# A change to a kernel

A Trainium2 kernel in raw Bass. Each change is traced through the code before it is run; then its result is given, and at the end why.

## The inputs

From the reference program:

~~~python
kernel_name = 'mk_decoder_postln_d2_seqx_r4_27cb67'
~~~

The reference program's inputs, by name, type and shape:

~~~text
x: float32 [2, 1024, 256]
ctx_1024: float32 [2, 77, 256]
mask_BxS2_ik0: int32 [2, 77]
mask_Bx1x1xS2_ff1: float32 [2, 1, 1, 77]
L0_attn_W_in: float32 [256, 256]
L0_attn_W_router: float32 [4, 256]
L0_attn_W_kv: float32 [256, 256]
L0_attn_W_beta: float32 [128, 256]
L0_attn_b_beta: float32 [4, 32]
L0_attn_W_q: float32 [32, 256]
L0_attn_W_out: float32 [256, 32]
L0_xattn_Wq: float32 [256, 256]
L0_xattn_bq: float32 [256]
L0_xattn_Wk: float32 [256, 256]
L0_xattn_bk: float32 [256]
L0_xattn_Wv: float32 [256, 256]
L0_xattn_bv: float32 [256]
L0_xattn_Wo: float32 [256, 256]
L0_xattn_bo: float32 [256]
L0_ffn_proj: float32 [256, 16]
L0_ffn_C1: float32 [16, 128]
L0_ffn_Win1: float32 [257, 128]
L0_ffn_Wout1: float32 [1024, 128]
L0_ffn_C2: float32 [16, 128]
L0_ffn_Win2: float32 [1025, 128]
L0_ffn_Wout2: float32 [256, 128]
L1_attn_W_qkv: float32 [256, 3072]
L1_attn_W_out: float32 [1024, 256]
L1_xattn_wq: float32 [256, 256]
L1_xattn_bq: float32 [256]
L1_xattn_wk: float32 [256, 256]
L1_xattn_bk: float32 [256]
L1_xattn_wv: float32 [256, 256]
L1_xattn_bv: float32 [256]
L1_xattn_wo: float32 [256, 256]
L1_xattn_bo: float32 [256]
L1_ffn_w_gate: float32 [704, 256]
L1_ffn_w_up: float32 [704, 256]
L1_ffn_w_down: float32 [256, 704]
~~~

## The kernel

This version passes the check below. Parts that the changes do not touch are left out, as marked.

~~~python
import concourse.bass as bass
from concourse import mybir
from contextlib import ExitStack
F32 = mybir.dt.float32
BF16 = mybir.dt.bfloat16
I32 = mybir.dt.int32
ALU = mybir.AluOpType
ACT = mybir.ActivationFunctionType
AX = mybir.AxisListType
P = 128
B, T, D = 2, 1024, 256
KT = D // P
NB, NS = 4, 32
GT = 256
NG = T // GT
GN = B * GT
# ... lines 17 to 19 left out
GCH = GT // CH
# ... lines 21 to 40 left out
def wait_apart(eng, passed, sem, value):
    value = eng.compute_val(value)
    eng.wait_ge(*passed)
    eng.wait_ge(sem, value)
class Links:
# ... lines 46 to 57 left out
class Room:
# ... lines 59 to 61 left out
    def sb(self, name, shape, dt=F32):
        return self.ctx.enter_context(self.nc.sbuf_tensor(f"{self.stage}_{name}", shape, dt))
    def ps(self, name, shape):
        return self.ctx.enter_context(self.nc.psum_tensor(f"{self.stage}_{name}", shape, F32))
    def sem(self, name):
        self.sems.append(self.ctx.enter_context(self.nc.semaphore(f"{self.stage}_{name}")))
# ... lines 68 to 110 left out
class StepsIn:
    STORED = 16 * (1 + B * NB + 1)
    PER_LOAD = 16 * (NB + 1)
    def __init__(self, room, k_rows, coef_rows):
# ... lines 115 to 117 left out
        self.gate = room.sb("gate", [P, 2, GT, B])
        self.loaded = [room.sem("in_loaded0"), room.sem("in_loaded1")]
        self.stored = [room.sem("rows_stored0"), room.sem("rows_stored1")]
    def load(self, sp, c):
        h = c % 2
        for n in range(NB):
            sp.dma_start(self.keys[n * NS:(n + 1) * NS, h, :, :, :].rearrange("p b s j -> p b (s j)"),
                         self.k_rows[n, :, bass.ts(c, CH), :].rearrange("b s j -> b (s j)").partition_broadcast(NS))\
              .then_inc(self.loaded[h], 16)
        sp.dma_start(self.cbuf[:, h, :, :, :].rearrange("p k b s -> p (k b s)"), self.coef_rows[c, :, :]).then_inc(self.loaded[h], 16)
def project(nc, ident, shift, corner, qmask, xT, w_inT, w_krT, w_q4T, w_vT, w_betaT, b_beta, k_rows, coef_rows, gate_rows,
            w_last, qbd, steps_in):
    NKR = P + NB
    with ExitStack() as ctx:
# ... lines 132 to 135 left out
        xin, xp = sb("xin", [P, KT, B, GT]), sb("xp", [P, KT, GN])
        ebeta, inv = sb("ebeta", [P, GN]), sb("inv", [P, GN])
        coef2, krow2, gate2 = steps_in.coef, steps_in.krow, steps_in.gate
        wsh = sb("wsh", [P, B, GT + 1])
# ... lines 140 to 150 left out
        loaded, x_loaded, stored = sem("loaded"), sem("x_loaded"), steps_in.stored
# ... lines 152 to 163 left out
        def _(sp):
# ... lines 165 to 167 left out
            def load(g):
                for k in range(KT):
                    sp.dma_start(xin[:, k, :, :], xT[k * P:(k + 1) * P, :, bass.ts(g, GT)]).then_inc(x_loaded, 16)
            def store(g):
                done = stored[g % 2]
                sp.wait_ge(rows_ready, g + 1)
                for b in range(B):
                    for n in range(NB):
                        sp.dma_start(k_rows[n, b, bass.ts(g, GT), :].rearrange("(j p) c -> p j c", p=P),
                                     krow2[:, g % 2, 2 * b:2 * b + 2, n, :]).then_inc(done, 16)
                sp.wait_ge(gate_ready, g + 1)
                sp.dma_start(gate_rows[:, bass.ts(g, GT), :], gate2[:, g % 2, :, :]).then_inc(done, 16)
                sp.wait_ge(feat_ready, g + 1)
                sp.dma_start(coef_rows[bass.ts(g, GCH), :, :].rearrange("c p f -> p c f"),
                             coef2[:, g % 2, :, :, :, :].rearrange("p c k b s -> p c (k b s)")).then_inc(done, 16)
            load(0)
            for g in range(NG):
                if g < NG - 1:
                    sp.wait_ge(in_ready, g + 1)
                    load(g + 1)
                if g == 2:
                    sp.wait_ge(stored[0], steps_in.STORED)
                    for c in range(2):
                        steps_in.load(sp, c)
                store(g)
        @block.tensor
        def _(pe):
# ... lines 195 to 204 left out
            for g in range(NG):
                pe.wait_ge(xp_ready, (g + 1) * KT)
                for w, to, ready in ((wbeta, 3, beta_ready), (wv, 2, v_ready)):
# ... lines 208 to 211 left out
                    mm.then_inc(ready, 1)
# ... lines 213 to 222 left out
                if g < NG - 1:
# ... lines 224 to 237 left out
        def _(act):
# ... lines 239 to 245 left out
            for g in range(NG):
# ... lines 247 to 255 left out
                if g < NG - 1:
                    take_in(g + 1)
                act.wait_ge(spread, g + 1)
                if g >= 2:
                    act.wait_ge(stored[g % 2], steps_in.STORED)
# ... lines 261 to 263 left out
        def _(dve):
# ... lines 265 to 276 left out
            for g in range(NG):
# ... lines 278 to 286 left out
                for b in range(B):
                    ins = dve.tensor_tensor(
                        qbd[:, g * GN:(g + 1) * GN].rearrange("p (t s b) -> p t s b", s=2, b=B)[:, :, :, b],
                        bank[0][:, b * GT:(b + 1) * GT].rearrange("p (t s) -> p t s", s=2),
                        bcast(qmask[:, :].rearrange("p (s b) -> p s b", b=B)[:, :, b], 1, GT // 2), ALU.mult)
# ... lines 292 to 323 left out
                if g >= 2:
                    dve.wait_ge(stored[g % 2], steps_in.STORED)
# ... lines 326 to 343 left out
                link(dve.tensor_copy(wsh[:, :, 1:GT + 1], bank[6][:, :].rearrange("p (b t) -> p b t", b=B)))
                link(dve.tensor_copy(steps(WPREV), wsh[:, :, 0:GT].rearrange("p b (c s) -> p b c s", c=GCH)))
                link(dve.tensor_copy(wsh[:, :, 0], wsh[:, :, GT]))
                dve.tensor_copy(w_last[:, :], wsh[:, :, GT]).then_inc(feat_ready, 1)
                link.close()
def in_turns(*chains):
    chains = list(chains)
    while chains:
        chains = [c for c in chains if next(c, chains) is not chains]
class Chain:
    TILES = GT // P
# ... lines 355 to 362 left out
CTILES = Chain.TILES
class ChainLinks(Links):
# ... lines 365 to 373 left out
class Norm:
    LINKS = 3
    def __init__(self, ch, name, src, x, y_ready, half, free=None, bank=3):
        self.ch, self.src, self.x, self.y_ready, self.half, self.free, self.bank = ch, src, x, y_ready, half, free, bank
        self.stats = ch.sb(name + "_stats", [P, CTILES, 6])
        self.mv, self.rstd, self.var = ch.sb(name + "_mv", [P, CTILES, 2]), ch.sb(name + "_rstd", [P, CTILES]), ch.sb(name + "_var", [P, CTILES])
        self.var_ready, self.rstd_ready, self.ready, self.links = (
            ch.sem(name + "_var_ready"), ch.sem(name + "_rstd_ready"), ch.sem(name + "_ready"), ch.sem(name + "_links"))
    def dve(self, dve, g):
        link = ChainLinks(dve, self.links, self.LINKS, g)
        if self.free:
            yield
            dve.wait_ge(self.free, g * 16 + 16)
        yield
        dve.wait_ge(self.y_ready, g + 1)
        for j in range(CTILES):
            ins = dve.tensor_tensor(self.x[:, j, :], self.src[:, j, :], self.ch.y(j, self.bank), ALU.add)
        yield from link(ins)
        for j in range(CTILES):
            ins = dve.bn_stats(self.stats[:, j, :], self.x[:, j, :])
        yield from link(ins, (self.y_ready, 1))
        for j in range(CTILES):
            ins = dve.bn_aggr(self.mv[:, j, :], self.stats[:, j, :])
        yield from link(ins)
        dve.tensor_scalar(self.var[:, :], self.mv[:, :, 1], LN_EPS, None, ALU.add).then_inc(self.var_ready, 1)
        yield
        dve.wait_ge(self.rstd_ready, g + 1)
        for j in range(CTILES):
            ins = dve.tensor_scalar(self.x[:, j, :], self.x[:, j, :], self.mv[:, j, 0:1], self.rstd[:, j:j + 1],
                                    ALU.subtract, ALU.mult)
        ins.then_inc(self.ready, 1)
        link.close()
    def pool(self, pool, g):
        yield
        pool.wait_ge(self.var_ready, g + 1)
        pool.tensor_tensor(self.rstd[:, :], self.var[:, :], self.half[:, 0:CTILES], ALU.pow).then_inc(self.rstd_ready, 1)
class Flip:
    def __init__(self, ch, name, x, x_ready, xT, ident, stride=0):
        self.ch, self.x, self.x_ready, self.xT, self.ident, self.stride = ch, x, x_ready, xT, ident, stride
        self.flipped, self.ready = ch.sem(name + "_flipped"), ch.sem(name + "_ready")
    def pe(self, pe, g):
        yield
        pe.wait_ge(self.x_ready, g + 1)
        for k in range(KT):
            for j in range(CTILES):
                mm = pe.transpose(self.ch.banks[2][:, k * GT + j * P:k * GT + (j + 1) * P], self.x[:, j, k * P:(k + 1) * P], self.ident[:, :])
        mm.then_inc(self.flipped, 1)
    def act(self, act, g):
        yield
        act.wait_ge(self.flipped, g + 1)
        to = self.xT[:, :, bass.ts(g, GT)] if self.stride else self.xT[:, :, :]
        act.activation(to, self.ch.banks[2][:, :].rearrange("p (k t) -> p k t", k=KT), ACT.Copy).then_inc(self.ready, 1)
class ContextWeights:
    LOADS = 16 * 11
    def __init__(self, room, name, keep_masked, banks, ident, ones, blockmask, headmask):
# ... lines 429 to 436 left out
        self.bias3, self.onesb = sb("bias3", [P, B, S2], BF16), sb("onesb", [P, GT], BF16)
# ... lines 438 to 445 left out
    def load(self, sp, wq, wk, wv, wo, bq, bk, bv, bo, ctxT, mask):
        for i, w in enumerate((wq, wk, wv, wo)):
            sp.dma_start(self.w[:, i, :, :], w.rearrange("(k p) c -> p k c", p=P)).then_inc(self.loaded, 16)
        for i, b in enumerate((bq, bk)):
            sp.dma_start(self.bqk[:, i, :], b).then_inc(self.loaded, 16)
        for i, b in enumerate((bv, bo)):
            sp.dma_start(self.bvo[:, i, :], b.rearrange("(o c) -> o c", o=1)).then_inc(self.loaded, 16)
        for k in range(KT):
            sp.dma_start(self.ctxT[:, k, :, :], ctxT[k * P:(k + 1) * P, :, :]).then_inc(self.loaded, 16)
        to = self.mask[:, :, :].bitcast(I32) if not self.keep_masked else self.mask[:, :, :]
        sp.dma_start(to, mask.partition_broadcast(P)).then_inc(self.loaded, 16)
# ... lines 457 to 511 left out
class CrossAttention:
    BANK_HEADS = ((0, 6), (6, 12), (12, 16))
    def __init__(self, ch, w):
        self.ch, self.w = ch, w
        sb, sem = (lambda n, s, dt=F32: ch.sb("xa_" + n, s, dt)), (lambda n: ch.sem("xa_" + n))
        self.q, self.qb, self.prob = sb("q", [P, KT, GT]), sb("qb", [P, KT, GT], BF16), sb("prob", [S2, KT, QUADS, 2, GT])
        self.top, self.wide_top, self.topT = sb("top", [P, CTILES, H]), sb("wide_top", [P, CTILES, P]), sb("topT", [P, GT])
        self.rden, self.aT = sb("rden", [P, KT, GT]), sb("aT", [P, KT, GT])
# ... lines 520 to 523 left out
    def pe(self, pe, g, xT, x_flipped):
# ... lines 525 to 527 left out
        for f in range(KT):
            for k in range(KT):
                mm = pe.matmul(banks[3][:, f * GT:(f + 1) * GT], w.w[:, 0, k, f * P:(f + 1) * P], xT[:, k, :], start=(k == 0), stop=(k == KT - 1))
# ... lines 531 to 551 left out
        for f in range(KT):
# ... lines 553 to 557 left out
            for e in range(2):
                for c in range(QUADS):
                    rows = slice(c * QUAD, c * QUAD + 3)
                    pe.matmul(banks[c][0:S2, e * GT:(e + 1) * GT], w.bias3[rows, b, :], w.onesb[rows, :], start=True, stop=False)
                for c in range(QUADS):
                    rows = slice(c * QUAD, (c + 1) * QUAD)
                    pe.matmul(banks[c][0:S2, e * GT:(e + 1) * GT], w.keys[rows, f, b, e, :], self.q[rows, f, :], start=False, stop=False)
                for c in range(QUADS):
                    rows = slice(c * QUAD, (c + 1) * QUAD)
                    mm = pe.matmul(banks[c][0:S2, e * GT:(e + 1) * GT], w.minus[rows, 2 * f + e, :], self.topT[rows, :], start=False, stop=True)
# ... lines 568 to 570 left out
        for f in range(KT):
            for bank, of in ((0, lambda c, e: w.vals[:, f, b, c, e, :]), (1, lambda c, e: w.headmask[0:S2, e, 0:QUAD])):
                for e in range(2):
                    for c in range(QUADS):
                        mm = pe.matmul(banks[bank][c * QUAD:(c + 1) * QUAD, f * GT:(f + 1) * GT], of(c, e), self.prob[:, f, c, e, :],
# ... lines 576 to 584 left out
    def act(self, act, g):
        w, banks = self.w, self.ch.banks
        yield
        act.wait_ge(self.q_made, g + 1)
        for to in (self.qb, self.q):
            for f in range(KT):
                ins = act.activation(to[:, f, :], banks[3][:, f * GT:(f + 1) * GT], ACT.Identity, bias=w.bqk[:, 0, f:f + 1])
        ins.then_inc(self.q_ready, 1)
        yield
        act.wait_ge(self.top_made, g + 1)
        act.activation(self.topT[:, :], banks[3][:, 0:GT], ACT.Copy).then_inc(self.topT_ready, 1)
        for f in range(KT):
            yield
            act.wait_ge(self.s_ready, g * KT + (f + 1))
            for c in range(QUADS):
                act.activation(self.prob[:, f, c, :, :].rearrange("s e t -> s (e t)"), banks[c][0:S2, :], ACT.Exp, scale=HD ** -0.5)\
                   .then_inc(self.p_ready, 1)
    LINKS = 1 + 1
    def dve(self, dve, g):
        link = ChainLinks(dve, self.links, self.LINKS, g)
        banks = self.ch.banks
        for j in range(CTILES):
            yield
            dve.wait_ge(self.r_ready, g * CTILES + (j + 1))
            for bank, (h0, h1) in zip(banks, self.BANK_HEADS):
                ins = dve.tensor_reduce(self.top[:, j, h0:h1], bank[:, 0:(h1 - h0) * S2].rearrange("p (h s) -> p h s", h=h1 - h0), AX.X, ALU.max)
            if j < CTILES - 1:
                ins.then_inc(self.r_taken, 1)
            else:
                yield from link(ins)
        for j in range(CTILES):
            ins = dve.tensor_copy(self.wide_top[:, j, :].rearrange("p (c r) -> p c r", c=QUADS)[:, :, 0:2 * KT].rearrange("p c (f e) -> p f c e", f=KT),
                                  self.top[:, j, :].rearrange("p (f c e) -> p f c e", f=KT, c=QUADS))
        ins.then_inc(self.top_ready, 1)
        yield
        dve.wait_ge(self.a_made, g + 1)
        yield from link(dve.reciprocal(self.rden[:, :, :].rearrange("p f t -> p (f t)"), banks[1][:, :]))
        dve.tensor_tensor(self.aT[:, :, :].rearrange("p f t -> p (f t)"), banks[0][:, :], self.rden[:, :, :].rearrange("p f t -> p (f t)"), ALU.mult)\
           .then_inc(self.a_ready, 1)
        link.close()
class EntmaxWeights:
# ... lines 626 to 634 left out
    def load(self, sp, proj, c1, win1, wout1T, c2, win2, wout2T):
        def go(to, src):
            sp.dma_start(to, src).then_inc(self.loaded, 16)
        go(self.proj[:, :, :], proj.rearrange("(k p) c -> p k c", p=P))
        go(self.c[:, 0, :], c1)
        go(self.c[:, 1, :], c2)
        go(self.w1[:, :, :], win1[0:D, :].rearrange("(k p) c -> p k c", p=P))
        go(self.b1[:, :], win1[D:D + 1, :].rearrange("o r -> r o"))
        go(self.o1[:, :], wout1T)
        go(self.w2[:, :, :], win2[0:O1, :].rearrange("(k p) c -> p k c", p=P))
        go(self.b2[:, :], win2[O1:O1 + 1, :].rearrange("o r -> r o"))
        go(self.o2[:, :], wout2T)
# ... lines 647 to 654 left out
class Beside:
    def __init__(self, *parts):
        self.parts, self.at = list(parts), None
    def until(self, step):
        while self.parts:
            base, part = self.parts[0]
            if self.at is None:
                self.at = base + next(part)
            if self.at > step:
                return
            slot = next(part, None)
            self.at = None if slot is None else base + slot
            if slot is None:
                self.parts.pop(0)
class StepLinks:
# ... lines 670 to 676 left out
class StepNorm:
    def __init__(self, room, name, x, y, y_ready, half):
# ... lines 679 to 681 left out
        self.var_ready, self.rstd_ready, self.low_ready, self.ready = (
            room.sem(name + "_var_ready"), room.sem(name + "_rstd_ready"), room.sem(name + "_low_ready"), room.sem(name + "_ready"))
    def dve(self, dve, i, link, at):
        yield at
        dve.wait_ge(self.y_ready, i + 1)
        dve.bn_stats(self.stats[:, 0, :], self.y[0])
        yield at + 0.5
        ins = dve.bn_stats(self.stats[:, 1, :], self.y[1])
        yield from link(ins, at + 1)
        dve.bn_aggr(self.mv[:, 0, :], self.stats[:, 0, :])
        yield at + 1.5
        ins = dve.bn_aggr(self.mv[:, 1, :], self.stats[:, 1, :])
        yield from link(ins, at + 2)
        dve.tensor_scalar(self.var[:, :], self.mv[:, :, 1], LN_EPS, None, ALU.add).then_inc(self.var_ready, 1)
        yield at + 4
        dve.wait_ge(self.rstd_ready, i + 1)
        dve.scalar_tensor_tensor(self.low[:, :], self.mv[:, :, 0], -1.0, self.rstd[:, :], ALU.mult, ALU.mult).then_inc(self.low_ready, 1)
    def pool(self, pool, i):
        pool.wait_ge(self.var_ready, i + 1)
        pool.tensor_tensor(self.rstd[:, :], self.var[:, :], self.half[:, 0:B], ALU.pow).then_inc(self.rstd_ready, 1)
    def act(self, act, i, at):
        yield at
        act.wait_ge(self.low_ready, i + 1)
        act.activation(self.x[:, 0, :], self.y[0], ACT.Identity, bias=self.low[:, 0:1], scale=self.rstd[:, 0:1])
        yield at + 1
        act.activation(self.x[:, 1, :], self.y[1], ACT.Identity, bias=self.low[:, 1:2], scale=self.rstd[:, 1:2]).then_inc(self.ready, 1)
class StepLayer:
# ... lines 709 to 711 left out
    def __init__(self, room, banks, acc, context, experts, ident, half, root, wout, xT_all, read_summed):
# ... lines 713 to 727 left out
        self.x_loaded, self.gate_loaded, self.stored = sem("x_loaded"), sem("gate_loaded"), sem("stored")
# ... lines 729 to 745 left out
        self.norm1 = StepNorm(room, "st_norm1", self.x, [k[0][:, 0:D], k[1][:, 0:D]], self.y1_ready, half)
        self.norm2 = StepNorm(room, "st_norm2", self.x, [k[0][:, 0:D], k[1][:, 0:D]], self.y2_ready, half)
        self.norm3 = StepNorm(room, "st_norm3", self.x, [k[2][:, 0:D], k[3][:, 0:D]], self.y3_ready, half)
    def turn(self, pe, i, norm, bank, at):
        yield at
        pe.wait_ge(norm.ready, i + 1)
# ... lines 752 to 755 left out
    def scores(self, pe, f):
        w, banks = self.w, self.banks
        for e in range(2):
            for j in range(B):
                part = slice(j * P, (j + 1) * P)
# ... lines 761 to 764 left out
                for c in range(QUADS):
                    rows = slice(c * QUAD, (c + 1) * QUAD)
                    pe.matmul(banks[c][0:S2, (e * B + j) * P:(e * B + j + 1) * P], w.keys[rows, f, j, e, :], self.q[rows, f, part],
                              start=False, stop=False)
                for c in range(QUADS):
                    rows = slice(c * QUAD, (c + 1) * QUAD)
                    mm = pe.matmul(banks[c][0:S2, (e * B + j) * P:(e * B + j + 1) * P], w.minus[rows, 2 * f + e, :], self.topT[rows, part],
# ... lines 772 to 785 left out
    def pe(self, pe, i):
        w, ff, banks, y = self.w, self.f, self.banks, self.norm1.y
# ... lines 788 to 794 left out
        yield from self.turn(pe, i, self.norm1, banks[3], self.TURN1)
# ... lines 796 to 835 left out
        for j in range(B):
            pe.matmul(self.norm2.y[j], w.ones[0:1, 0:P], w.bvo[:, 1, :], start=True, stop=False)
            pe.matmul(self.norm2.y[j], self.ident[:, :], self.x[:, j, :], start=False, stop=False)
        for f in range(KT):
            yield (self.OUT - 3, self.OUT)[f]
            pe.wait_ge(self.a_ready, KT * i + f + 1)
            for j in range(B):
                mm = pe.matmul(self.norm2.y[j], self.aT[:, f, j * P:(j + 1) * P], w.w[:, 3, f, :], start=False, stop=(f == KT - 1))
        mm.then_inc(self.y2_ready, 1)
        yield from self.turn(pe, i, self.norm2, banks[2], self.TURN2)
        yield self.GATE
        pe.wait_ge(self.xT_ready, 2 * i + 2)
        for j in range(B):
            for k in range(KT):
                pe.matmul(banks[3][:, j * E16:(j + 1) * E16], self.xT[:, k, j * P:(j + 1) * P], ff.proj[:, k, :], start=(k == 0), stop=(k == KT - 1))
        for k in range(KT):
            mm = pe.matmul(banks[4][:, 0:2 * P], ff.w1[:, k, :], self.xT[:, k, :], start=(k == 0), stop=(k == KT - 1))
# ... lines 853 to 860 left out
        for n in range(2):
            mm = pe.matmul(banks[n][:, 0:2 * P], ff.c[:, n, :], self.eT[:, :], start=True, stop=True)
        mm.then_inc(self.g_made, 1)
        for n in range(4):
# ... lines 865 to 871 left out
            for m in range(2):
                mm = pe.matmul(self.h_banks[n][:, m * 2 * P:(m + 1) * 2 * P], ff.o1[:, (2 * n + m) * P:(2 * n + m + 1) * P], self.zT[:, 0, :],
                               start=True, stop=True)
            mm.then_inc(self.h_made, 1)
        for n in range(4):
            yield self.H + 4.5 + n
            pe.wait_ge(self.h_ready, 4 * i + n + 1)
            for o in (2 * n, 2 * n + 1):
                mm = pe.matmul(banks[0][:, 0:2 * P], ff.w2[:, o, :], self.hT[:, o, :], start=(o == 0), stop=(o == ff.OT - 1))
        mm.then_inc(self.z2_made, 1)
        for j in range(B):
            pe.matmul(self.norm3.y[j], self.ident[:, :], self.x[:, j, :], start=True, stop=False)
        yield self.Z1 + 1
        pe.wait_ge(self.z1_ready, i + 1)
        for j in range(B):
            mm = pe.matmul(self.norm3.y[j], self.zT[:, 1, j * P:(j + 1) * P], ff.o2[:, :], start=False, stop=True)
        mm.then_inc(self.y3_ready, 1)
        yield from self.turn(pe, i, self.norm3, banks[4], self.TURN3)
    def act(self, act, i):
        w, ff, banks = self.w, self.f, self.banks
# ... lines 892 to 897 left out
        if i > 0:
            act.wait_ge(self.stored, 16 * i)
        yield from self.norm1.act(act, i, self.READ1 + 5)
# ... lines 901 to 903 left out
        for n, (to, ready) in enumerate(((self.qb, self.qb_ready), (self.q, self.q_ready))):
# ... lines 905 to 909 left out
            ins.then_inc(ready, 1)
# ... lines 911 to 920 left out
        yield from self.norm2.act(act, i, self.READ2 + 5.5)
# ... lines 922 to 926 left out
        act.activation(self.zb[:, :], banks[4][:, 0:2 * P], ACT.Identity, bias=ff.b1[:, :]).then_inc(self.zb_ready, 1)
# ... lines 928 to 937 left out
        yield from self.norm3.act(act, i, self.READ3 + 5)
# ... lines 939 to 942 left out
    def pool(self, pool, i):
        self.norm1.pool(pool, i)
        self.norm2.pool(pool, i)
        pool.wait_ge(self.ss_ready, i + 1)
        pool.tensor_tensor(self.erstd[:, :], self.evar[:, :], self.half[:, 0:B], ALU.pow).then_inc(self.rs_ready, 1)
        pool.wait_ge(self.d_ready, i + 1)
        pool.tensor_tensor(self.sq[:, :, :], self.delta[:, :, :], self.root[:, :, :], ALU.pow).then_inc(self.root_ready, 1)
        self.norm3.pool(pool, i)
    def dve(self, dve, i, link):
        ff, banks = self.f, self.banks
# ... lines 953 to 961 left out
        yield from self.norm1.dve(dve, i, link, self.READ1)
        for j in range(B):
            for n, (bank, (h0, h1)) in enumerate(zip(self.rough_banks[j], CrossAttention.BANK_HEADS)):
# ... lines 965 to 974 left out
        for f in range(KT):
            at = (self.RDEN0, self.RDEN1)[f]
            for n in range(4):
# ... lines 978 to 980 left out
                part = slice(n * P // 2, (n + 1) * P // 2)
                ins = dve.reciprocal(self.rden[:, f, part], banks[4 - f][:, 2 * P:4 * P][:, part])
            yield from link(ins, at + 2)
            dve.tensor_tensor(self.aT[:, f, :], banks[4 - f][:, 0:2 * P], self.rden[:, f, :], ALU.mult).then_inc(self.a_ready, 1)
        yield from self.norm2.dve(dve, i, link, self.READ2)
        at = self.SORT
# ... lines 987 to 1022 left out
        ins = dve.tensor_tensor_scan(sums[:, :, :, :].rearrange("p n j e -> p (n j e)"), ff.runs[:, :],
                                     zs[:, :, :, :].rearrange("p n j e -> p (n j e)"), 0.0, ALU.mult, ALU.add)
        yield from link(ins, at + 10)
        ins = dve.tensor_tensor(sums[:, :, :, :].rearrange("p n j e -> p (n j) e"), sums[:, :, :, :].rearrange("p n j e -> p (n j) e"),
                                bcast(ff.rk[:, :], 1, 2 * B), ALU.mult)
# ... lines 1028 to 1033 left out
        ins = dve.tensor_tensor(delta, delta, bcast(ff.rk[:, :], 1, B), ALU.add)
# ... lines 1035 to 1044 left out
        ins = dve.tensor_tensor(self.hit[:, :, :], bcast(ff.kk[:, :], 1, B), bcast(self.st[:, :], 2, E16), ALU.is_equal)
# ... lines 1046 to 1062 left out
        dve.scalar_tensor_tensor(self.zT[:, 1, :], banks[0][:, 0:2 * P], ff.b2[:, :], self.g[:, :], ALU.add, ALU.mult).then_inc(self.z1_ready, 1)
        yield from self.norm3.dve(dve, i, link, self.READ3)
def mix_layer(nc, ident, ones, blockmask, headmask, steps_in, gate_rows, qbd, w_last, x_in, w_outT, xattn_w, ctxT, mask, ffn_w,
# ... lines 1066 to 1069 left out
    with ExitStack() as ctx:
        room = Room(nc, ctx, "mix")
        sb, sem = room.sb, room.sem
        keys, cbuf, in_loaded = steps_in.keys, steps_in.cbuf, steps_in.loaded
# ... lines 1074 to 1080 left out
        out = room.ps("out", [P, 512])
        flip, acc = out[:, 0:2 * P], out[:, 2 * P:2 * P + ROUND * B]
        banks = [room.ps(f"bank{i}", [P, 512]) for i in range(5)]
        keys_ready, flipped, flat_ready, read_summed = sem("keys_ready"), sem("flipped"), sem("flat_ready"), sem("read_summed")
        zeroed, w_loaded, pair_loaded = sem("zeroed"), sem("w_loaded"), sem("pair_loaded")
        c_ready = [sem(f"c_ready{b}") for b in range(B)]
        kept = [sem(f"kept{b}") for b in range(B)]
        gap_ready = [sem(f"gap_ready{b}") for b in range(B)]
        state_ready = [sem(f"state_ready{b}") for b in range(B)]
        pre_ready = [sem(f"pre_ready{b}") for b in range(B)]
        context = ContextWeights(room, "xa", False, banks, ident, ones, blockmask, headmask)
        context.setup_room(room)
        experts = EntmaxWeights(room, "ff")
        layer = StepLayer(room, banks, acc, context, experts, ident, half, root, wout, xT_all, read_summed)
        ctx.callback(room.clear_sems)
        block = ctx.enter_context(nc.Block())
        PER_LOAD = steps_in.PER_LOAD
        @block.sync
        def _(sp):
            def load_gate(i):
                sp.dma_start(layer.gate[:, :, :], gate_rows[:, bass.ts(i, ROUND), :]).then_inc(layer.gate_loaded, 16)
            def load_x(i):
                sp.dma_start(layer.xin[:, :, :], x_in[:, bass.ts(i, ROUND), :].rearrange("b p c -> p b c")).then_inc(layer.x_loaded, 16)
# ... lines 1104 to 1111 stand in the diff
                sp.dma_start(wout[n * NS:(n + 1) * NS, :], w_outT).then_inc(w_loaded, 16)
# ... lines 1113 to 1118 stand in the diff
                steps_in.load(sp, c + 2)
                i, at = c // PER, c % PER
                if at == 0 and i >= 2:
                    store(i - 2)
                if at == 3 and i >= 1:
                    sp.wait_ge(layer.mixed, i)
                    load_gate(i)
                    sp.wait_ge(layer.y1_ready, i)
                    load_x(i)
            store(NI - 2)
            store(NI - 1)
            sp.wait_ge(layer.stored, 16 * NI)
            sp.wait_ge(pair_loaded, 16)
        @block.vector
        def _(dve):
            dve.memset(state[:, 1, :, :, :], 0.0).then_inc(zeroed, 1)
            dve.memset(cand[:, :, :, :], 0.0).then_inc(zeroed, 1)
            dve.memset(gap[:, :], 0.0)
            dve.memset(half[:, :], -0.5)
            dve.memset(root[:, :, :], 0.5)
            dve.memset(layer.wide_top[:, :, :], 0.0)
            dve.wait_ge(zeroed, 2)
            for b in range(B):
# ... lines 1142 to 1159 left out
            def set_up(link):
                yield 30
                for n, ins in enumerate(context.setup_dve_steps(dve)):
# ... lines 1163 to 1226 left out
        def _(pe):
            def turn_states(c, part):
                if part == 0:
# ... lines 1230 to 1233 left out
                if c + part > 0:
                    pe.wait_ge(flat_ready, c * FLIPS + 2 * part)
                for i in range(2):
                    n = 4 * part + 2 * i
# ... lines 1238 to 1245 left out
            def set_up():
# ... lines 1247 to 1250 left out
                pe.wait_ge(w_loaded, 16 * NB)
# ... lines 1252 to 1260 left out
            for part in range(4):
                turn_states(NCH - 1, part)
            read_out(NCH - 1)
            beside.until(2 * T)
def self_attention(nc, ident, ones, xT, w, w_qkv, aT_rows):
    NQ = T // P
    HALF = T // 2
# ... lines 1268 to 1273 left out
    PIECE = HALF // 4
    with ExitStack() as ctx:
# ... lines 1276 to 1287 left out
        stored = [sem("stored0"), sem("stored1")]
# ... lines 1289 to 1293 left out
        class Fills:
# ... lines 1295 to 1303 left out
        class Ahead(Fills):
# ... lines 1305 to 1309 left out
        def each_pair(eng, pair):
            for b in range(B):
                pair(b, b, b == 0, False)
            with eng.Fori(1, PAIRS - 1, 1) as h:
# ... lines 1314 to 1318 left out
        def _(sp):
            def load(h, columns, loaded):
                sp.dma_start(w[:, :, columns], w_qkv[h, :, columns].rearrange("(k p) c -> p k c", p=P) if isinstance(h, int) else
                             w_qkv[bass.ds(h, 1), :, columns].rearrange("o (k p) c -> p (o k) c", p=P)).then_inc(loaded, 16)
            def store(h, n, b, hf):
                wait_apart(sp, (setup, 1), normed, n * 2 + (hf + 1))
                sp.dma_start(aT_rows[bass.ts(h, P), b, hf * HALF:(hf + 1) * HALF], aT[:, hf, :]).then_inc(stored[hf], 16)
            def stores(h, n, b, first, last):
                fills = Fills(n, first, last)
                more = b == 0 and not (isinstance(h, int) and h == PAIRS - 1)
                if more:
                    wait_apart(sp, (setup, 1), made, fills.after("Q1"))
                    load(h + 1, slice(0, 2 * P), qk_loaded)
                store(h, n, b, 0)
                if more:
                    wait_apart(sp, (setup, 1), made, fills.after("V1"))
                    load(h + 1, slice(2 * P, 3 * P), v_loaded)
                store(h, n, b, 1)
            for b in range(B):
                stores(0, b, b, b == 0, False)
            with sp.Fori(1, PAIRS - 1, 1) as h:
# ... lines 1340 to 1343 left out
            for hf in range(2):
                sp.wait_ge(stored[hf], 16 * N)
# ... lines 1346 to 1485 left out
        def _(act):
            def take(fills, name, b, bank=misc[:, :]):
# ... lines 1488 to 1492 left out
                else:
                    c, part = int(name[0] == "K"), slice(half * HALF, (half + 1) * HALF)
                    act.activation(qkb[:, b, c, part], bank, ACT.Copy)
                    act.activation(qk[:, b, c, part], bank, ACT.Copy).then_inc(taken, 1)
# ... lines 1497 to 1540 left out
        def _(pool):
# ... lines 1542 to 1548 left out
            def norm(hp, n, hf):
                pool.wait_ge(inverted, hp * 4 + 4)
                pool.wait_ge(o_copied, hp + 1)
                wait(pool, stored[hf], n * 16)
# ... lines 1553 to 1569 left out
        def _(dve):
# ... lines 1571 to 1584 left out
            def invert(hp, made_at, i):
# ... lines 1586 to 1588 left out
                part = slice(i * PIECE, (i + 1) * PIECE)
                dve.reciprocal(rden[:, part], den[:, part]).then_inc(inverted, 1)
# ... lines 1591 to 1622 left out
class Fp4Weights:
# ... lines 1624 to 1632 left out
    def setup_room(self, room):
# ... lines 1634 to 1638 left out
        self.work = QuantiseRoom(room.sb, "ff", self.FT * D)
    def load(self, sp, w_gate, w_up, w_down):
        whole = (self.FT - 1) * P
        for i, w in enumerate((w_gate, w_up)):
            sp.dma_start(self.rows[:, i, 0:self.FT - 1, :], w[0:whole, :].rearrange("(r p) c -> p r c", p=P)).then_inc(self.loaded, 16)
            sp.dma_start(self.rows[0:FI - whole, i, self.FT - 1, :], w[whole:FI, :]).then_inc(self.loaded, 16)
        sp.dma_start(self.rowsd[:, :, :], w_down.rearrange("(k p) c -> p k c", p=P)).then_inc(self.loaded, 16)
    def setup_dve(self, dve):
# ... lines 1647 to 1649 left out
        for n, rows in enumerate((self.rows[:, 0, :, :], self.rows[:, 1, :, :], self.rowsd[:, :, :])):
# ... lines 1651 to 1687 left out
class QuantiseRoom:
# ... lines 1689 to 1701 left out
    yield dve.tensor_reduce(amax, src, AX.X, ALU.max, apply_absolute_value=True), False
# ... lines 1703 to 1710 left out
class Fp4FFN:
# ... lines 1712 to 1714 left out
    def __init__(self, ch, w):
        self.ch, self.w = ch, w
        sb, sem = (lambda n, s: ch.sb("ff_" + n, s)), (lambda n: ch.sem("ff_" + n))
        self.xq, self.xqT = sb("xq", [P, CTILES, D]), sb("xqT", [P, KT, GT])
# ... lines 1719 to 1724 left out
    def pe(self, pe, g):
# ... lines 1726 to 1728 left out
        for k in range(KT):
            for j in range(CTILES):
                mm = pe.transpose(banks[2][:, k * GT + j * P:k * GT + (j + 1) * P], self.xq[:, j, k * P:(k + 1) * P], w.ident[:, :])
# ... lines 1732 to 1744 left out
        for j in range(CTILES):
            for part in range(2):
                yield
                if part == 0:
                    pe.wait_ge(self.hq_ready, g * CTILES + (j + 1))
                if j + part > 0:
                    pe.wait_ge(self.hT_ready, g * (2 * CTILES) + (2 * j + part))
                for r in range(3):
                    c0 = (3 * part + r) * P
# ... lines 1754 to 1763 left out
    def act(self, act, g):
        banks = self.ch.banks
        yield
        act.wait_ge(self.x_flipped, g + 1)
        act.activation(self.xqT[:, :, :].rearrange("p k t -> p (k t)"), banks[2][:, :], ACT.Copy).then_inc(self.xT_ready, 1)
        for j in range(CTILES):
            yield
            act.wait_ge(self.gu_ready, g * CTILES + (j + 1))
            act.activation(self.gate[:, 0:self.SPLIT], banks[0][:, :], ACT.Silu)
            act.activation(self.gate[:, self.SPLIT:FI], banks[1][:, 0:self.REST], ACT.Silu).then_inc(self.gate_ready, 1)
        for j in range(CTILES):
            for part in range(2):
                yield
                act.wait_ge(self.h_flipped, g * (2 * CTILES) + (2 * j + part + 1))
                whole = 3 - part
                ins = act.activation(self.hqT[:, j, 3 * part:3 * part + whole, :].rearrange("p r t -> p (r t)"), banks[3][:, 0:whole * P], ACT.Copy)
                if part == 1:
                    ins = act.activation(self.hqT[0:FI % P, j, 5, :], banks[3][0:FI % P, 2 * P:3 * P], ACT.Copy)
                ins.then_inc(self.hT_ready, 1)
    LINKS = Fp4Weights.QLINKS * (1 + CTILES)
    def dve(self, dve, g, x, x_ready):
        link = ChainLinks(dve, self.links, self.LINKS, g)
        banks = self.ch.banks
        yield
        dve.wait_ge(x_ready, g + 1)
        for ins, last in quantise(dve, self.work, self.xq[:, :, :], x[:, :, :]):
            if last:
                ins.then_inc(self.xq_ready, 1)
            else:
                yield from link(ins)
        for j in range(CTILES):
            yield
            dve.wait_ge(self.gate_ready, g * CTILES + (j + 1))
            up = self.SPLIT - self.REST
            dve.tensor_tensor(self.h[:, 0:up], self.gate[:, 0:up], banks[1][:, self.REST:self.SPLIT], ALU.mult)
            dve.tensor_tensor(self.h[:, up:FI], self.gate[:, up:FI], banks[2][:, 0:FI - up], ALU.mult).then_inc(self.h_ready, 1)
            yield
            dve.wait_ge(self.h_ready, g * CTILES + (j + 1))
            if j > 0:
                dve.wait_ge(self.h_flipped, g * (2 * CTILES) + 2 * j)
            for ins, last in quantise(dve, self.work, self.hq[:, :], self.h[:, :]):
                if last:
                    ins.then_inc(self.hq_ready, 1)
                else:
                    yield from link(ins)
        link.close()
def prepare(nc, context, fp4, xattn_w, ctxT, mask, ffn_w):
    with ExitStack() as ctx:
        room = Room(nc, ctx, "prep")
        context.setup_room(room)
        fp4.setup_room(room)
        block = ctx.enter_context(nc.Block())
        @block.sync
        def _(sp):
            fp4.load(sp, *ffn_w)
            context.load(sp, *xattn_w, ctxT, mask)
        @block.tensor
        def _(pe):
            context.setup_pe(pe)
            fp4.setup_pe(pe)
        @block.scalar
        def _(act):
            context.setup_act(act)
            fp4.setup_act(act)
        @block.vector
# ... lines 1829 to 1834 stand in the diff
        room = Room(nc, ctx, "two")
        banks = [room.ps(f"bank{i}", [P, 512]) for i in range(8)]
        half, wo, w_loaded = room.sb("half", [P, CTILES]), room.sb("wo", [P, CT, D]), room.sem("w_loaded")
        context = ContextWeights(room, "xa", True, banks[0:4], ident, ones, blockmask, headmask)
        fp4 = Fp4Weights(room, "ff", banks[4:8], ident)
        prepare(nc, context, fp4, xattn_w, ctxT, mask, ffn_w)
        class Sublayers:
            def __init__(self, b):
                self.ch = ch = Chain(room, b, banks[4 * b:4 * b + 4])
                self.xin, self.x, self.xT = ch.sb("xin", [P, CTILES, D]), ch.sb("x", [P, CTILES, D]), ch.sb("xT", [P, KT, GT])
                self.aT = ch.sb("aT", [P, CT, GT])
                self.in_loaded, self.a_loaded, self.y_ready, self.stored = (
                    ch.sem("in_loaded"), ch.sem("a_loaded"), ch.sem("y_ready"), ch.sem("stored"))
                self.norm1 = Norm(ch, "norm1", self.xin, self.x, self.y_ready, half, self.stored, bank=0)
                self.flip1 = Flip(ch, "flip1", self.x, self.norm1.ready, self.xT, ident)
                self.xa = CrossAttention(ch, context)
                self.norm2 = Norm(ch, "norm2", self.x, self.x, self.xa.y_ready, half)
                self.ff = Fp4FFN(ch, fp4)
                self.norm3 = Norm(ch, "norm3", self.x, self.x, self.ff.y_ready, half)
            def pe(self, pe, g):
                yield
                pe.wait_ge(self.a_loaded, g * 16 + 16)
                for j in range(CTILES):
                    for c in range(CT):
                        mm = pe.matmul(self.ch.y(j, 0), self.aT[:, c, j * P:(j + 1) * P], wo[:, c, :], start=(c == 0), stop=(c == CT - 1))
# ... lines 1860 to 1877 stand in the diff
        chains = [Sublayers(b) for b in range(B)]
        block = ctx.enter_context(nc.Block())
        @block.sync
        def _(sp):
            def load(g, c):
                sp.dma_start(c.xin[:, :, :], x_rows[c.ch.b, bass.ts(g, GT), :].rearrange("(j p) c -> p j c", p=P)).then_inc(c.in_loaded, 16)
                sp.dma_start(c.aT[:, :, :], aT_rows[:, c.ch.b, bass.ts(g, GT)].rearrange("(c p) t -> p c t", p=P)).then_inc(c.a_loaded, 16)
# ... lines 1885 to 1915 stand in the diff
            for c in chains:
# ... lines 1917 to 1924 stand in the diff
        room = Room(nc, ctx, "all")
        ident, ones = room.sb("ident", [P, P]), room.sb("ones", [P, P])
        blockmask, headmask = room.sb("blockmask", [P, HF]), room.sb("headmask", [P, HF, P])
        keep_ctx = ExitStack()
        keep = Room(nc, keep_ctx, "keep")
        xT_all, w_pair = keep.sb("xT", [P, KT, B, T]), keep.sb("w_pair", [P, KT, 3 * P])
        mixer_ctx = ExitStack()
        mixer = Room(nc, mixer_ctx, "mixer")
        w_last = mixer.sb("w_last", [P, B])
        shift, corner, qmask = mixer.sb("shift", [P, P]), mixer.sb("corner", [P, P]), mixer.sb("qmask", [P, 4])
        qbd = mixer.sb("qbd", [P, T * B])
        def scratch(name, *shape):
            return nc.dram_tensor(name, shape, F32, kind="Internal").ap()
        k_rows = scratch("k_rows", NB, B, T, KROW)
        coef_rows, gate_rows = scratch("coef_rows", NCH, P, NCOEF * B * CH), scratch("gate_rows", P, T, B)
        x_rows, aT_rows = scratch("x_rows", B, T, D), scratch("aT_rows", AH * AD, B, T)
        steps_in = StepsIn(mixer, k_rows, coef_rows)
        mixer_ctx.callback(mixer.clear_sems)
        constants(nc, ident, ones, blockmask, headmask, shift, corner, qmask)
        project(nc, ident, shift, corner, qmask, a["xT"], a["w_inT"], a["w_krT"], a["w_q4T"], a["w_vT"], a["w_betaT"], a["b_beta"],
                k_rows, coef_rows, gate_rows, w_last, qbd, steps_in)
        mix_layer(nc, ident, ones, blockmask, headmask, steps_in, gate_rows, qbd, w_last, a["x"], a["w_outT"],
                  [a["x0_w" + c] for c in "qkvo"] + [a["x0_b" + c] for c in "qkvo"], a["ctxT"], a["mask0"],
# ... lines 1948 to 1954 left out
def layout(v):
# ... lines 1956 to 1958 left out
    one, two = "L0_xattn_", "L1_xattn_"
# ... lines 1960 to 1968 left out
    for i, c in enumerate("qkvo"):
        lay["x0_w" + c], lay["x0_b" + c] = v[one + "W" + c].T, v[one + "b" + c]
        lay["x1_w" + c], lay["x1_b" + c] = v[two + "w" + c], v[two + "b" + c]
# ... lines 1972 to 1979 left out
def kernel(**inputs):
# ... lines 1981 to 1989 left out
    outs = [nc.dram_tensor(f"out_{i}", s, F32, kind="ExternalOutput").ap() for i, s in enumerate(OUTS)]
# ... lines 1991 to 1994 left out
~~~

## The check

Each version is built for the chip and then run in the instruction-level simulator with its race detector on. The run must end, and the outputs must be finite and agree with the reference within bounds. A version can fail by a data race, a semaphore race, a deadlock, NaN or inf, wrong values, a read of memory that it has not written, or a refusal by the build. The simulator fills memory that was never written with NaN and refuses most reads of bytes that still belong to an earlier tile. The race detector takes semaphore waits and drains, with what follows from them, as order. Queue order serves between TensorE's matmuls and transposes, except in the row-tile case below; on another engine it does not order a compute instruction's write after an earlier compute instruction's read, whatever the distance. It also counts as data races, when nothing orders them, two engines on one PSUM bank and 32-partition quadrant, reads included; two matmuls from different row tiles of one tiling mode into one bank and quadrant; and two Pool instructions in which different Q7 cores both read or both write the same 16 partitions, the cores being counted from each operand's start partition. A wait on an engine's compute instruction covers its earlier compute instructions. Most reads of SBUF or PSUM bytes last written under another tensor's name are refused, padding included.

## Change 1, to the kernel above

~~~diff
--- before.py
+++ after.py
@@ -1104,8 +1104,6 @@
             def store(i):
                 sp.wait_ge(layer.norm3.ready, i + 1)
                 sp.dma_start(x_rows[:, bass.ts(i, ROUND), :].rearrange("b p c -> p b c"), layer.x[:, :, :]).then_inc(layer.stored, 16)
-            for n in range(2):
-                sp.wait_ge(steps_in.stored[n], steps_in.STORED * NG // 2)
             context.load(sp, *xattn_w, ctxT, mask)
             experts.load(sp, *ffn_w)
             for n in range(NB):
@@ -1113,6 +1111,8 @@
             sp.dma_start(w_pair[:, :, :], w_qkv[0, :, :].rearrange("(k p) c -> p k c", p=P)).then_inc(pair_loaded, 16)
             load_gate(0)
             load_x(0)
+            for n in range(2):
+                sp.wait_ge(steps_in.stored[n], steps_in.STORED * NG // 2)
             for c in range(NCH - 2):
                 for b in range(B):
                     sp.wait_ge(c_ready[b], (c + 1) * CH + 1)
@@ -1829,6 +1829,25 @@
         def _(dve):
             fp4.setup_dve(dve)
             context.setup_dve(dve)
+def in_time(*parts):
+    parts = [(iter(times), part) for times, part in parts]
+    due = []
+    for n, (times, part) in enumerate(parts):
+        next(part)
+        due.append((next(times), n))
+    while due:
+        at, n = min(due)
+        due.remove((at, n))
+        times, part = parts[n]
+        if next(part, parts) is not parts:
+            due.append((next(times), n))
+class PhaseTimes:
+    PE = (0, 8.5, 13, 17, 20, 25, 26.5, 33, 39, 47), (8, 10.5, 18, 26, 28, 36, 38, 40)
+    ACT = (12, 15, 25.5, 30, 36), (9.5, 16, 24, 27.5, 29.5, 37.5, 39.5)
+    POOL = (9.5,), (2.5, 50)
+    DVE = ((-1, -1, 7, 8, 8.8, 9.1, 10.4, 19, 22, 24.4, 43, 46.5),
+           (0, 0.9, 1.7, 2, 3.4, *(4.2 + 0.6 * k for k in range(9)), 17, *(18 + 0.8 * k for k in range(9)),
+            25.5, *(26.5 + 0.8 * k for k in range(9)), 47.5, 48.4, 49.2, 49.5, 51))
 def second_layer(nc, ident, ones, blockmask, headmask, x_rows, aT_rows, w_o, xattn_w, ctxT, mask, ffn_w, out):
     CT = AH * AD // P
     with ExitStack() as ctx:
@@ -1860,18 +1879,20 @@
                 mm.then_inc(self.y_ready, 1)
                 yield from self.flip1.pe(pe, g)
                 yield from self.xa.pe(pe, g, self.xT, self.flip1.ready)
-                yield from self.ff.pe(pe, g)
             def act(self, act, g):
-                for part in (self.flip1, self.xa, self.ff):
+                for part in (self.flip1, self.xa):
                     yield from part.act(act, g)
             def pool(self, pool, g):
-                for part in (self.norm1, self.norm2, self.norm3):
-                    yield from part.pool(pool, g)
+                yield from self.norm1.pool(pool, g)
             def dve(self, dve, g):
                 yield
                 dve.wait_ge(self.in_loaded, g * 16 + 16)
                 yield from self.norm1.dve(dve, g)
                 yield from self.xa.dve(dve, g)
+            def ff_pool(self, pool, g):
+                for part in (self.norm2, self.norm3):
+                    yield from part.pool(pool, g)
+            def ff_dve(self, dve, g):
                 yield from self.norm2.dve(dve, g)
                 yield from self.ff.dve(dve, g, self.x, self.norm2.ready)
                 yield from self.norm3.dve(dve, g)
@@ -1885,31 +1906,41 @@
             sp.dma_start(wo[:, :, :], w_o.rearrange("(k p) c -> p k c", p=P)).then_inc(w_loaded, 16)
             for c in chains:
                 load(0, c)
-            def store(g):
-                for c in chains:
-                    wait_apart(sp, (w_loaded, 16), c.norm3.ready, g + 1)
-                    sp.dma_start(out[c.ch.b, bass.ts(g, GT), :].rearrange("(j p) c -> p j c", p=P), c.x[:, :, :]).then_inc(c.stored, 16)
-            with sp.Fori(0, NG - 1, 1) as g:
-                for c in chains:
-                    wait_apart(sp, (w_loaded, 16), c.norm1.ready, g + 1)
-                    load(g + 1, c)
-                store(g)
-            store(NG - 1)
+            def store(g, c):
+                sp.wait_ge(c.norm3.ready, g + 1)
+                sp.dma_start(out[c.ch.b, bass.ts(g, GT), :].rearrange("(j p) c -> p j c", p=P), c.x[:, :, :]).then_inc(c.stored, 16)
+            def load_next(g, c):
+                if g < NG:
+                    sp.wait_ge(c.norm1.ready, g)
+                    load(g, c)
+            one, two = chains
+            load_next(1, one)
+            for g in range(NG):
+                load_next(g + 1, two)
+                store(g, one)
+                load_next(g + 2, one)
+                store(g, two)
             for c in chains:
                 sp.wait_ge(c.stored, 16 * (NG + 1))
+        def phases():
+            one, two = chains
+            yield (one, 0), None
+            for g in range(NG):
+                yield (two, g), (one, g)
+                yield (one, g + 1) if g + 1 < NG else None, (two, g)
         @block.tensor
         def _(pe):
             pe.wait_ge(w_loaded, 16)
-            with pe.Fori(0, NG, 1) as g:
-                in_turns(*(c.pe(pe, g) for c in chains))
+            for x, f in phases():
+                in_time(*([(PhaseTimes.PE[0], x[0].pe(pe, x[1]))] if x else []), *([(PhaseTimes.PE[1], f[0].ff.pe(pe, f[1]))] if f else []))
         @block.scalar
         def _(act):
-            with act.Fori(0, NG, 1) as g:
-                in_turns(*(c.act(act, g) for c in chains))
+            for x, f in phases():
+                in_time(*([(PhaseTimes.ACT[0], x[0].act(act, x[1]))] if x else []), *([(PhaseTimes.ACT[1], f[0].ff.act(act, f[1]))] if f else []))
         @block.gpsimd
         def _(pool):
-            with pool.Fori(0, NG, 1) as g:
-                in_turns(*(c.pool(pool, g) for c in chains))
+            for x, f in phases():
+                in_time(*([(PhaseTimes.POOL[0], x[0].pool(pool, x[1]))] if x else []), *([(PhaseTimes.POOL[1], f[0].ff_pool(pool, f[1]))] if f else []))
         @block.vector
         def _(dve):
             dve.memset(half[:, :], -0.5)
@@ -1917,8 +1948,8 @@
                 dve.memset(c.xa.wide_top[:, :, :], 0.0)
             for c in chains:
                 dve.memset(c.x[:, 0, 0:1], 0.0).then_inc(c.stored, 16)
-            with dve.Fori(0, NG, 1) as g:
-                in_turns(*(c.dve(dve, g) for c in chains))
+            for x, f in phases():
+                in_time(*([(PhaseTimes.DVE[0], x[0].dve(dve, x[1]))] if x else []), *([(PhaseTimes.DVE[1], f[0].ff_dve(dve, f[1]))] if f else []))
 OUTS = [(B, T, D)]
 def program(nc, a, outs):
     with ExitStack() as ctx:
~~~

### Trace

1. The diff, hunk by hunk.
 - `mix_layer` sync: the two waits on `steps_in.stored[n]` move below `context.load`, `experts.load`, the `wout` and `w_pair` loads, `load_gate(0)` and `load_x(0)`.
 - New `in_time` and `PhaseTimes`: a merge of generators by slot time.
 - `Sublayers`: the ff part leaves `pe`, `act`, `pool`, `dve`. `ff_pool` and `ff_dve` are new.
 - sync of `second_layer`: `Fori` becomes a Python loop; `load_next` and `store(g, c)` replace the old order; `wait_apart` goes.
 - PE, ACT, Pool, DVE: `Fori` with `in_turns` becomes `phases()` with `in_time`.

2. Moved wait. Which early DMA reads DRAM written by `project`? Only `load_gate(0)`, from `gate_rows[:, bass.ts(0, ROUND), :]`. `acc` takes `ROUND * B` columns behind 256 in a 512-column bank, so ROUND ≤ 128, inside group 0 (rows 0 to 255). In `project`, sync at g == 2 runs `sp.wait_ge(stored[0], steps_in.STORED)`, with STORED = 16 * (1 + 8 + 1) = 160. `stored[0]` is raised only by groups 0 and 2, and `store(2)` is issued after that wait, so 160 means every group 0 DMA has landed. The Trainium skill's DMA page says the full increment means landed data. The same sync queue issues `load_gate(0)` later, so the read is ordered.

3. Could an early load overwrite SBUF that a late store of groups 2 or 3 still reads? The stores read `krow2`, `gate2`, `coef2`, all from `steps_in`, which lives in the `mixer` room across both stages. The early loads go into `mix` and `keep` buffers. The waits, at 160 * 4 // 2 = 320, still stand before `steps_in.load(sp, 2)`, the first read of groups' later rows there, and before the room is cleared.

4. Does `in_time` run out of times? It takes one time per yield.
 - ACT X: flip 1, then q, top and two f: 5; the tuple has 5. ACT F: 1 + 2 + 4 = 7; tuple 7.
 - Pool: 1 and 2; tuples 1 and 2.
 - DVE X, one yield per link: 1 + (1 + 1 + 3 + 1) + (2 + 1 + 1 + 1) = 12; tuple 12.
 - DVE F: norm 5, then 1 + QLINKS, twice 2 + QLINKS, norm 5. The tuple gives 5, 9, 1 + 9, 1 + 9, 5, which fits QLINKS = 8.
 - PE's yields and the `quantise` body are partly left out. PE's 10 fits y, flip, q, two rough steps, top, two scores, values, out; its 8 fits flip, two gate/up, four flips, out.

5. Do two active parts share a chain? `phases()` yields (one,0); (two,0)+(one,0); (one,1)+(two,0); ...; (two,3)+(one,3); None+(two,3). Each pair has different chains, so different groups of four PSUM banks. Within a chain every engine still runs xa g, ff g, xa g + 1, as before, each g exactly once.

6. Cross-engine cycles within a phase, X for xa and F for ff. PE order: X0, F8, X8.5, F10.5, X13, X17, F18, X20, X25, F26, X26.5, F28, X33, F36, F38, X39, F40, X47. Some consumers stand at an earlier time than their producer.
 - PE F8 waits for `xq_ready` at DVE F9.0. DVE before it has X7, which waits for `y_ready` from PE X0, ahead of F8. No cycle.
 - PE X8.5 waits for `norm1.ready` at DVE X10.4, which waits for Pool X9.5, which waits for DVE X9.1. None waits for PE beyond X0 and F8.
 - DVE F26.5 waits `h_flipped` for both flips of j = 0, thus PE F28. That waits for ACT F27.5, behind ACT X25.5, which waits for PE X25 and DVE X24.4, both already ahead. The tie at 24.4 joins independent chains, so either order serves.

7. The remaining slots. ACT order F9.5, X12, X15, F16, F24, X25.5, F27.5, F29.5, X30, X36, F37.5, F39.5 follows PE F8, X8.5, X13, F10.5, F18, X25, F26, F28, X26.5, X33, F36, F38. DVE F17 follows ACT F16; DVE X19 and X22 follow PE X17 and X20; DVE X43 follows PE X39; DVE F47.5 follows PE F40. Pool F2.5 follows DVE F2 and Pool F50 follows F49.5. F0 of the next phase waits for PE X47 of the last one. No cycle shows.

8. Sync by hand. `load_next(1, one)` waits `norm1.ready` ≥ 1. g = 0: load 1 of two, store 0 of one, load 2 of one at ready ≥ 2, store 0 of two. Phase (one,1): DVE waits stored ≥ 32, met by store 0 of one, which needs only phase (two,0)+(one,0). Phase (two,1): stored of two ≥ 32 needs load 2 of one, whose `norm1` g = 1 ran a phase earlier. g = 2 loads 3 of two and skips 4 of one; g = 3 skips both loads and stores each. Final stored is 16 + 4 * 16 = 80 = 16 * (NG + 1).

9. Is a buffer overwritten early? `load_next(g, c)` waits for `norm1.ready` ≥ g; that instruction follows the read of `xin` and the wait for the matmuls that read `aT`. `x` is rewritten at g + 1 only after the `stored` wait, which also follows the DMA's read. PE's bank 0 write at g + 1 follows PE's ff waits on `hT_ready`, which follow ACT's Silu reads. Norm3 reads bank 3; the next `q` matmul there follows `norm1.ready` of g + 1, later on DVE. `mv` of norm3 is rewritten after `stored`, itself behind `norm3.ready`. These are chain-local waits, unaffected by the new interleave.

10. Do integer g values work where register values stood? `self_attention` already calls `wait_apart` with integer values for its first pairs, and `bass.ts` with integers. The removed `wait_apart` calls carried only an already satisfied `w_loaded` wait; PE keeps its own for `wo`.

11. Forecast: no fault is met. The riskiest new access is `load_gate(0)` ahead of the stored waits, closed by `sp.wait_ge(stored[0], steps_in.STORED)` in `project`; next comes the slot order, closed by step 6. Residual doubt lies in the omitted PE yields and `ChainLinks`.

Verdict before the run: it passes the check (chance of passing: 85 in 100).

### Result

The version passed the check. It also gave the right result on a Trainium2 chip.

## Why change 1 passed

A near version deadlocked:

~~~text
DeadlockException: Deadlock detected!
simulate(): machine quiescent with 64 timeline(s) still parked — deadlock:
  core 0 I-29406: parked on SemWait { wait: SyncWait { sync_type: semaphore, id: 107, ant_name: Some("two_norm1_ready1"), wait_mode: sem_ge_imm, wait_value: Some(2), wait_reg: None }, receive_overhead_ns: 0 }
  core 0 I-29957: parked on SemWait { wait: SyncWait { sync_type: semaphore, id: 128, ant_name: Some("two_ff_xq_ready0"), wait_mode: sem_ge_imm, wait_value: Some(2), wait_reg: None }, receive_overhead_ns: 29 }
[cut]
~~~

From that version to this one:

~~~diff
--- before.py
+++ after.py
@@ -1910,14 +1910,15 @@
                 sp.wait_ge(c.norm3.ready, g + 1)
                 sp.dma_start(out[c.ch.b, bass.ts(g, GT), :].rearrange("(j p) c -> p j c", p=P), c.x[:, :, :]).then_inc(c.stored, 16)
+            def load_next(g, c):
+                if g < NG:
+                    sp.wait_ge(c.norm1.ready, g)
+                    load(g, c)
+            one, two = chains
+            load_next(1, one)
             for g in range(NG):
-                for c in chains:
-                    if g < NG - 1:
-                        sp.wait_ge(c.norm1.ready, g + 1)
-                        load(g + 1, c)
-                    if c is chains[1] and g > 0:
-                        store(g - 1, chains[1])
-                    if c is chains[1]:
-                        store(g, chains[0])
-            store(NG - 1, chains[1])
+                load_next(g + 1, two)
+                store(g, one)
+                load_next(g + 2, one)
+                store(g, two)
             for c in chains:
                 sp.wait_ge(c.stored, 16 * (NG + 1))
~~~

The easiest place to break is the sync queue in `second_layer`: it both feeds and drains two chains whose phases are staggered. `norm1` of chain two at g = 1 first waits `dve.wait_ge(self.free, g * 16 + 16)`, which is `stored` ≥ 32. The memset gives 16, and only the store of (two, 0) gives the rest.

The near version at g = 1 waited for `norm1.ready` ≥ 2 of chain two before it issued `store(g - 1, chains[1])`. That readiness needs the store queued behind it. The message fits: one timeline is parked on `two_norm1_ready1` ≥ 2, which is this sync wait. The wait on `two_ff_xq_ready0` ≥ 2 is likely PE. DVE slot -1 of (two, 1) stands before slot 0 of (one, 1), so the blocked DVE never makes that `xq`.

Here `store(g, two)` ends trip 0, before trip 1 calls `load_next(g + 1, two)` with its wait for 2. The earlier `load_next(g + 2, one)` waits for `norm1.ready` ≥ 2 of chain one. That needs `store(0, one)`, already issued. The old loop was safe because `store(g)` stored both chains before the next trip's waits. The rule comes from the code: a queue parked on a wait issues nothing behind it.

The trace in hindsight. Step 8 decided it: it runs the sync queue by hand and places the store of (two, 0) ahead of the wait for 2. The closing step ranks slot order instead of this queue among the main risks, though the near version broke at the queue.

Step 10 says the removed calls carried "only an already satisfied w_loaded wait". At the first removed call the sync queue had only issued the `wo` load and had not waited on it, so that wait could still block. What makes it redundant is that `norm1.ready` follows PE's `pe.wait_ge(w_loaded, 16)`.

Steps 4, 6 and 7 rest on left-out PE yields, `quantise` and `ChainLinks`. The simulator pass settles that the slot order has no cycle there; the separate chip run gave the right result.

To carry over. When loads and stores of staggered chains share one in-order queue, check for each wait that what it waits for does not need a store issued later on that same queue, counting through the first two trips.
